# A change to a kernel

A Trainium2 kernel in Tile. Each change is traced through the code before it is run; then its result is given, and at the end why.

## The inputs

From the reference program:

~~~python
kernel_name = 'mk_gps_d1_gnn_r8_8fad8c'
~~~

The reference program's inputs, by name, type and shape:

~~~text
x: float32 [6250, 256]
src: int32 [200000]
dst: int32 [200000]
L0_gnn_W0: float32 [256, 256]
L0_gnn_att_src0: float32 [4, 64]
L0_gnn_att_dst0: float32 [4, 64]
L0_gnn_bias0: float32 [256]
L0_gnn_ln_g0: float32 [256]
L0_gnn_ln_b0: float32 [256]
L0_gnn_W1: float32 [256, 256]
L0_gnn_att_src1: float32 [4, 64]
L0_gnn_att_dst1: float32 [4, 64]
L0_gnn_bias1: float32 [256]
L0_gnn_ln_g1: float32 [256]
L0_gnn_ln_b1: float32 [256]
L0_gnn_W2: float32 [256, 256]
L0_gnn_att_src2: float32 [1, 256]
L0_gnn_att_dst2: float32 [1, 256]
L0_gnn_bias2: float32 [256]
L0_gnn_ln_g2: float32 [256]
L0_gnn_ln_b2: float32 [256]
L0_mix_Wqkv: float32 [768, 256]
L0_mix_ln1_g: float32 [256]
L0_mix_ln1_b: float32 [256]
L0_mix_W1: float32 [256, 256]
L0_mix_b1: float32 [256]
L0_mix_W2: float32 [256, 256]
L0_mix_b2: float32 [256]
L0_mix_ln2_g: float32 [256]
L0_mix_ln2_b: float32 [256]
L0_ffn_gamma: float32 [256]
L0_ffn_beta: float32 [256]
L0_ffn_Wr: float32 [256, 8]
L0_ffn_br: float32 [8]
L0_ffn_W1: float32 [8, 256, 512]
L0_ffn_b1: float32 [8, 512]
L0_ffn_W2: float32 [8, 512, 256]
L0_ffn_b2: float32 [8, 256]
~~~

## The kernel

This version passes the check below. Parts that the changes do not touch are left out, as marked.

~~~python
from contextlib import ExitStack
import concourse.bass as bass
import concourse.tile as tile
from concourse import mybir
from concourse._compat import with_exitstack
F32 = mybir.dt.float32
BF16 = mybir.dt.bfloat16
I32 = mybir.dt.int32
AF = mybir.ActivationFunctionType
OP = mybir.AluOpType
AX = mybir.AxisListType
PS = bass.MemoryType.PSUM
P = 128
N = 6250
NB = 49
NE = 200000
SP = 125
SC = 1600
JB = 13
ROWS = JB * P
SU = 31
NS = 52
NT = NS * SU
SUB = 8
HALF = 16
PAD_DST = 8192
C = 256
HEADS = 4
E = 8
HID = 512
LOW = -1e30
SLOPE = 0.2
LN_EPS = 1e-5
GRP = 4
def counting_sort(tc, pools, consts, key, n_bins, pay, out_rows, tag):
    nc = tc.nc
    sp, psum = pools
    cnt = sp.tile([SP, n_bins], F32, name=f"cnt{tag}")
    junk = sp.tile([SP, SC], F32, name="sort_scan")
    for k in range(n_bins):
        nc.vector.tensor_scalar(junk, key, float(k), None, op0=OP.is_equal, op1=OP.add,
                                accum_out=cnt[:, k:k + 1])
    p_tot = psum.tile([SP, P], F32, name="p_sort")
    nc.tensor.matmul(p_tot[:, :n_bins], consts["ones"][:SP, :SP], cnt, start=True, stop=True)
    tot = sp.tile([SP, n_bins], F32, name=f"tot{tag}")
    nc.vector.tensor_copy(tot, p_tot[:, :n_bins])
    end = sp.tile([SP, n_bins], F32, name=f"end{tag}")
    nc.vector.tensor_tensor_scan(end, tot, tot, 0.0, op0=OP.add, op1=OP.max)
    off = sp.tile([SP, n_bins], F32, name=f"off{tag}")
    nc.vector.tensor_sub(off, end, tot)
    p_base = psum.tile([SP, P], F32, name="p_sort")
    nc.tensor.matmul(p_base[:, :n_bins], consts["before"][:SP, :SP], cnt, start=True, stop=True)
    nc.vector.tensor_add(off, off, p_base[:, :n_bins])
    pos = sp.tile([SP, SC], F32, name="sort_pos")
    nc.vector.memset(pos, 0.0)
    for k in range(n_bins):
        mask = sp.tile([SP, SC], F32, name="sort_mask")
        nc.vector.tensor_scalar(mask, key, float(k), None, op0=OP.is_equal)
        run = sp.tile([SP, SC], F32, name="sort_scan")
        nc.vector.tensor_tensor_scan(run, mask, mask, off[:, k:k + 1], op0=OP.add, op1=OP.max)
        nc.vector.copy_predicated(pos, mask.bitcast(I32), run)
    pos_i = sp.tile([SP, SC], I32, name="sort_pos_i")
    nc.vector.tensor_scalar(pos_i, pos, -1.0, None, op0=OP.add)
    group = f"scatter{tag}"
    for c in range(SC):
        st = nc.gpsimd.indirect_dma_start(
            out=out_rows, out_offset=bass.IndirectOffsetOnAxis(ap=pos_i[:, c:c + 1], axis=0),
            in_=pay[:, c, :], in_offset=None)
        if c:
            tc.declare_no_dep(st.ins, group=group, reason="no two edges have one place")
        tc.add_to_no_dep_group(group, st.ins)
def sort_edges(tc, consts, src, dst, rows2, by_lo, by_node, flat):
    nc = tc.nc
    with tc.tile_pool(name="sort", bufs=1) as sp, \
            tc.tile_pool(name="sort_ps", bufs=1, space=PS) as sps:
        pay = sp.tile([SP, SC, 2], I32, name="pay")
        for i, a in enumerate((src, dst)):
            col = sp.tile([SP, SC], I32, name="key_i")
            nc.sync.dma_start(col, a.rearrange("(p e) -> p e", e=SC))
            nc.vector.tensor_copy(pay[:, :, i], col)
        key = sp.tile([SP, SC], F32, name="key")
        for tag, rows in (("_lo", by_lo), ("_hi", by_node)):
            if tag == "_hi":
                pay = sp.tile([SP, SC, 2], I32, name="pay")
                nc.sync.dma_start(pay, by_lo.rearrange("(p c) t -> p c t", p=SP))
            key_i = sp.tile([SP, SC], I32, name="key_i")
# ... lines 87 to 92 left out
        pay = sp.tile([SP, SC, 2], I32, name="pay")
        nc.sync.dma_start(pay, by_node.rearrange("(p c) t -> p c t", p=SP))
        for i in range(2):
            col = sp.tile([SP, SC], I32, name="key_i")
# ... lines 97 to 99 left out
def edge_rows(tc, rows2, src, dst):
    nc = tc.nc
    full = NE // P
    for i, a in enumerate((src, dst)):
        nc.sync.dma_start(rows2[0:full, i, :], a[0:full * P].rearrange("(r e) -> r e", e=P))
        nc.sync.dma_start(rows2[full:full + 1, i, 0:NE - full * P],
                          a[full * P:NE].rearrange("(o e) -> o e", o=1))
def unordered(tc, tmp, psum, consts, dst):
    nc = tc.nc
    d = tmp.tile([SP, SC + 1], I32, name="ord_d")
# ... lines 110 to 113 left out
    fall = tmp.tile([SP, SC], F32, name="ord_f")
    nc.vector.tensor_tensor(fall, d[:, 1:], d[:, :SC], op=OP.is_lt)
    s = tmp.tile([SP, 1], F32, name="ord_s")
    nc.vector.tensor_reduce(s, fall, axis=AX.X, op=OP.add)
    pt = psum.tile([P, 512], F32, name="ps_a")
    nc.tensor.matmul(pt[:1, :1], s, consts["ones"][:SP, 0:1], start=True, stop=True)
    n = tmp.tile([1, 1], I32, name="ord_n")
    nc.vector.tensor_copy(n, pt[:1, :1])
    return n
def make_consts(tc, cp):
    nc = tc.nc
    consts = {}
    d = cp.tile([P, P], F32, name="d")
# ... lines 127 to 129 left out
    for name, op in (("ident", OP.is_equal), ("before", OP.is_gt)):
        t = cp.tile([P, P], F32, name=name)
        nc.vector.tensor_scalar(t, d, 0.0, None, op0=op)
        consts[name] = t
    ones = cp.tile([P, P], F32, name="ones")
    nc.vector.memset(ones, 1.0)
    lane = cp.tile([P, P], F32, name="lane")
    nc.gpsimd.iota(lane, pattern=[[1, P]], base=0, channel_multiplier=0,
                   allow_small_or_imprecise_dtypes=True)
    pidx = cp.tile([P, 1], F32, name="pidx")
# ... lines 140 to 143 left out
    hrow = cp.tile([HEADS, hs], F32, name="hrow")
    a = cp.tile([HEADS, hs], F32, name="hrow_a")
# ... lines 146 to 148 left out
    nc.vector.scalar_tensor_tensor(hrow, a, float(SU), hrow, op0=OP.is_lt, op1=OP.mult)
    hcol = cp.tile([P, HEADS], F32, name="hcol")
    b = cp.tile([P, HEADS], F32, name="hcol_a")
# ... lines 152 to 154 left out
    nc.vector.scalar_tensor_tensor(hcol, b, float(SU), hcol, op0=OP.is_lt, op1=OP.mult)
    cmask = cp.tile([P, SU], F32, name="cmask")
# ... lines 157 to 162 left out
def make_plan(tc, kp, tmp, psum, consts, rows2, cut_rows, lane_rows, joins):
# ... lines 164 to 167 left out
    def small(shape, name, dt=F32):
        return tmp.tile(shape, dt, name=name)
    last_i = small([P, JB, 1], "last_i", I32)
    nc.sync.dma_start(last_i, rows2.rearrange("(p j) s e -> p j s e", j=JB)[:, :, 1, P - 1:])
    last = small([P, JB], "last")
# ... lines 173 to 178 left out
                            th[:, :, None].to_broadcast([P, nth, JB]), op=OP.is_lt)
    nbelow = small([P, nth], "nbelow")
    nc.vector.tensor_reduce(nbelow, below, axis=AX.X, op=OP.add)
    pt = psum.tile([P, 512], F32, name="ps_a")
    nc.tensor.matmul(pt[:nth, :1], nbelow, ones[:, 0:1], start=True, stop=True)
    kc = small([nth, 1], "kc")
    nc.vector.tensor_copy(kc, pt[:nth, :1])
    kci = small([nth, 1], "kci", I32)
    nc.vector.tensor_copy(kci, kc)
    table = rows2.rearrange("r s e -> r (s e)")
    drow = small([nth, 2 * P], "drow", I32)
    nc.gpsimd.indirect_dma_start(out=drow, out_offset=None, in_=table,
                                 in_offset=bass.IndirectOffsetOnAxis(ap=kci[:, 0:1], axis=0))
    drf = small([nth, P], "drf")
    nc.vector.tensor_copy(drf, drow[:, P:])
    thp = small([nth, 1], "thp")
    nc.vector.tensor_scalar(thp, pidx[:nth], float(P), None, op0=OP.mult)
    junk = small([nth, P], "junk")
    cnt = small([nth, 1], "cnt")
    nc.vector.tensor_scalar(junk, drf, thp, None, op0=OP.is_lt, op1=OP.add, accum_out=cnt)
    start = small([nth, 1], "start")
    nc.vector.scalar_tensor_tensor(start, kc, float(P), cnt, op0=OP.mult, op1=OP.add)
    nextm = small([P, P], "nextm")
    nc.vector.tensor_scalar(nextm, d, -1.0, None, op0=OP.is_equal)
    pt = psum.tile([P, 512], F32, name="ps_a")
    nc.tensor.matmul(pt[:NB, :1], nextm[:nth, :NB], start, start=True, stop=True)
    stop = small([NB, 1], "stop")
    nc.vector.tensor_copy(stop, pt[:NB, :1])
    kf_i, kl_i = small([NB, 1], "kf_i", I32), small([NB, 1], "kl_i", I32)
    nc.vector.tensor_copy(kf_i, start[:NB])
    nc.vector.tensor_scalar(kf_i, kf_i, 7, None, op0=OP.logical_shift_right)
    nc.vector.tensor_scalar(kl_i, stop, 127.0, None, op0=OP.add)
    nc.vector.tensor_scalar(kl_i, kl_i, 7, None, op0=OP.logical_shift_right)
    kf, nk, some = small([NB, 1], "kf"), small([NB, 1], "nk"), small([NB, 1], "some")
    nc.vector.tensor_copy(kf, kf_i)
    nc.vector.tensor_copy(nk, kl_i)
    nc.vector.tensor_sub(nk, nk, kf)
    nc.vector.tensor_tensor(some, stop, start[:NB], op=OP.is_gt)
    nc.vector.tensor_mul(nk, nk, some)
    pt = psum.tile([P, 512], F32, name="ps_a")
    nc.tensor.matmul(pt[:NB, :1], consts["before"][:NB, :NB], nk, start=True, stop=True)
    s0, s1 = small([NB, 1], "s0"), small([NB, 1], "s1")
    nc.vector.tensor_copy(s0, pt[:NB, :1])
    nc.vector.tensor_add(s1, s0, nk)
    ob = small([NB, 2], "ob")
    nc.vector.tensor_sub(ob[:, 0:1], kf, s0)
    nc.vector.tensor_copy(ob[:, 1:2], pidx[:NB])
    it = small([NB, ROWS], "it")
    nc.gpsimd.iota(it, pattern=[[1, ROWS]], base=0, channel_multiplier=0,
                   allow_small_or_imprecise_dtypes=True)
    ge = small([NB, ROWS], "ge")
    nc.vector.tensor_scalar(ge, it, s0, None, op0=OP.is_ge)
    oh = small([NB, ROWS], "oh")
    nc.vector.scalar_tensor_tensor(oh, it, s1, ge, op0=OP.is_lt, op1=OP.mult)
    q["block_hot"] = kp.tile([NB, ROWS], BF16, name="block_hot")
    nc.vector.tensor_copy(q["block_hot"], oh)
    pt = psum.tile([P, 512], F32, name="ps_a")
    for j in range(JB):
        nc.tensor.matmul(pt[:, j * 2:j * 2 + 2], oh[:, j * P:(j + 1) * P], ob, start=True,
                         stop=True)
    kb = small([P, JB, 2], "kb")
    nc.vector.tensor_copy(kb.rearrange("p j t -> p (j t)"), pt[:, :2 * JB])
    tt = small([P, JB], "tt")
    nc.gpsimd.iota(tt, pattern=[[P, JB]], base=0, channel_multiplier=1,
                   allow_small_or_imprecise_dtypes=True)
    kt = small([P, JB], "kt", I32)
    nc.vector.tensor_add(kt, tt, kb[:, :, 0])
    r = small([P, JB, 2 * P], "r", I32)
    for j in range(JB):
        nc.gpsimd.indirect_dma_start(
            out=r[:, j, :], out_offset=None, in_=table,
            in_offset=bass.IndirectOffsetOnAxis(ap=kt[:, j:j + 1], axis=0))
    src, dst = small([P, JB, P], "src_r"), small([P, JB, P], "dst_r")
    nc.vector.tensor_copy(src, r[:, :, :P])
    nc.vector.tensor_copy(dst, r[:, :, P:])
    base = small([P, JB], "base")
    nc.vector.tensor_scalar(base, kb[:, :, 1], float(-P), None, op0=OP.mult)
    lane = small([P, JB, P], "lane_r")
    nc.vector.tensor_tensor(lane, dst, base[:, :, None].to_broadcast([P, JB, P]), op=OP.add)
# ... lines 258 to 267 left out
    nc.sync.dma_start(cut_rows.rearrange("(j p) e -> p j e", p=P), cut)
    q["cut_rows"], q["joins"] = cut_rows, joins
    first, last = small([P, JB], "first_d"), small([P, JB], "last_d")
    nc.vector.tensor_copy(first, dst[:, :, 0])
    nc.vector.tensor_copy(last, dst[:, :, P - 1])
    after = small([P, JB], "after")
    nc.vector.memset(after, -1.0)
    nc.vector.tensor_copy(after[:, :JB - 1], first[:, 1:])
    corner = small([P, P], "corner")
    nc.vector.tensor_scalar(corner, d, float(P - 1), None, op0=OP.is_equal)
    pt = psum.tile([P, 512], F32, name="ps_a")
    nc.tensor.matmul(pt[:, :JB], nextm, first, start=True, stop=False)
    nc.tensor.matmul(pt[:, :JB], corner, after, start=False, stop=True)
    goes_on = small([P, JB], "goes_on")
    nc.vector.tensor_tensor(goes_on, last, pt[:, :JB], op=OP.is_equal)
    nc.vector.tensor_scalar(turn[:, :, P - 1], goes_on, -1.0, 1.0, op0=OP.mult, op1=OP.add)
    for name, x, dt in (("src", src, I32), ("lane", lane, BF16), ("turn", turn, BF16)):
        out = kp.tile([P, ROWS], dt, name=f"{name}_c")
        for j0 in range(0, JB, GRP):
            n = min(GRP, JB - j0)
            pt = psum.tile([P, GRP * P], F32, name="ps_t")
            for j in range(n):
                nc.tensor.transpose(pt[:, j * P:(j + 1) * P], x[:, j0 + j, :], consts["ident"])
            nc.scalar.copy(out[:, j0 * P:(j0 + n) * P], pt[:, :n * P])
        q[name] = out
    rows = {}
    for name, x in (("f", first), ("l", last)):
        rep = small([P, JB, HEADS], f"rep_{name}")
        nc.vector.tensor_copy(rep, x[:, :, None].to_broadcast([P, JB, HEADS]))
        out = small([HEADS, ROWS], f"row_{name}")
        for j0 in range(0, JB, GRP):
            n = min(GRP, JB - j0)
            pt = psum.tile([P, GRP * P], F32, name="ps_t")
            for j in range(n):
                nc.tensor.matmul(pt[:HEADS, j * P:(j + 1) * P], rep[:, j0 + j, :],
                                 consts["ident"], start=True, stop=True)
            nc.vector.tensor_copy(out[:, j0 * P:(j0 + n) * P], pt[:HEADS, :n * P])
        rows[name] = out
    b4 = small([NB, HEADS], "b4")
    nc.vector.tensor_copy(b4, pidx[:NB].to_broadcast([NB, HEADS]))
    blk = small([HEADS, ROWS], "row_b")
    w = ROWS // 4
    for i in range(4):
        pt = psum.tile([P, 512], F32, name="ps_a")
        nc.tensor.matmul(pt[:HEADS, :w], b4, oh[:, i * w:(i + 1) * w], start=True, stop=True)
        nc.vector.tensor_copy(blk[:, i * w:(i + 1) * w], pt[:HEADS, :w])
    blk_of = kp.tile([1, NT], I32, name="blk_of")
    nc.vector.tensor_copy(blk_of, blk[0:1, :NT])
    q["blk_of"] = blk_of
    join = small([HEADS, ROWS + 1], "row_j")
    nc.vector.memset(join, 0.0)
    nc.vector.tensor_tensor(join[:, 1:ROWS], rows["f"][:, 1:], rows["l"][:, :ROWS - 1],
                            op=OP.is_equal)
    one = small([HEADS, ROWS], "row_1")
    nc.vector.tensor_tensor(one, rows["f"], rows["l"], op=OP.is_equal)
    for k, (name, x) in enumerate((("join", None), ("cut_f", join[:, :ROWS]),
                                   ("cut_b", join[:, 1:]))):
        src1 = join
        if x is not None:
            src1 = small([HEADS, ROWS], "row_x")
            nc.vector.tensor_mul(src1, one, x)
        out = small(list(src1.shape), f"{name}_row", BF16)
        nc.vector.tensor_scalar(out, src1, -1.0, -LOW, op0=OP.add, op1=OP.mult)
        nc.sync.dma_start(joins[k:k + 1, :src1.shape[1]], out[0:1])
    st = small([1, 2, NS], "st")
    nc.vector.scalar_tensor_tensor(st[:, 0, :], blk[0:1, 0:NT:SU], float(-P),
                                   rows["f"][0:1, 0:NT:SU], op0=OP.mult, op1=OP.add)
    nc.vector.tensor_copy(st[:, 1, :], join[0:1, 0:NT:SU])
    pt = psum.tile([P, 512], F32, name="ps_a")
    nc.tensor.matmul(pt[:, :2 * NS], ones[0:1, :], st.rearrange("o a s -> o (a s)"), start=True,
                     stop=True)
    jn = small([P, NS], "jn")
    nc.vector.tensor_copy(jn, pt[:, NS:2 * NS])
    star = kp.tile([P, NS], F32, name="star")
    nc.vector.scalar_tensor_tensor(star, pt[:, :NS], pidx, jn, op0=OP.is_equal, op1=OP.mult)
    q["star"] = star
    return q
def leaky(nc, out, x):
    nc.vector.scalar_tensor_tensor(out, x, SLOPE, x, op0=OP.mult, op1=OP.max)
def sum_messages(tc, pools, consts, q, node_rows, adn, h, acc):
    nc = tc.nc
    lp, gp, hp, tp, wk, pmp, exp_, smp = pools
    d1 = C // h + 1
    body = h * d1
    W = body + h
    hs = h * SU
    blk_of, cmask = q["blk_of"], consts["cmask"][:hs]
    hcol, hrow = consts["hcol"][:hs, :h], consts["hrow"][:h, :hs]
    adt = lp.tile([NB, 2 * h, 3, P], BF16, name="adt")
    for k0 in range(0, 2 * h, GRP):
        n = min(GRP, 2 * h - k0)
        pt = pmp.tile([P, GRP, P], F32, name="pm")
        for k in range(n):
            nc.tensor.transpose(pt[:NB, k, :], adn[:, :, k0 + k], consts["ident"])
        for j in range(3):
            nc.vector.tensor_copy(adt[:, k0:k0 + n, j, :], pt[:NB, :n, :])
            if j < 2:
                nc.vector.tensor_tensor(pt[:NB, :n, :], pt[:NB, :n, :],
                                        adt[:, k0:k0 + n, j, :], op=OP.subtract)
    subs = [(i, min(SUB, SU - i)) for i in range(0, SU, SUB)]
    run = lp.tile([HEADS, 1], F32, name="run0")
    nc.vector.memset(run, LOW)
    run = run[:h]
    def gather(s):
        g = []
        for c0, n in subs:
            t = gp.tile([P, SUB, W], F32, name="g")
            for c in range(n):
                i = s * SU + c0 + c
                nc.gpsimd.indirect_dma_start(
                    out=t[:, c, :], out_offset=None, in_=node_rows,
                    in_offset=bass.IndirectOffsetOnAxis(ap=q["src"][:, i:i + 1], axis=0))
            g.append(t)
        return g
    def spread(s):
        i0 = s * SU
        adc = wk.tile([P, 2 * h, 3, SU], BF16, name="adc")
        for k0 in (0, h):
            pt = smp.tile([P, 3 * h, SU], F32, name="sm")
            for k in range(3 * h):
                nc.tensor.matmul(pt[:, k, :], adt[:, k0 + k // 3, k % 3, :],
                                 q["block_hot"][:, i0:i0 + SU], start=True, stop=True)
            nc.scalar.copy(adc[:, k0:k0 + h].rearrange("p k j c -> p (k j) c"), pt)
        ex = exp_.tile([P, 2, 512], F32, name="ex")
        part = [ex[:, j, :HALF * 6 * h].rearrange("p (c k j) -> p c k j", k=2 * h, j=3)
                for j in range(2)]
        hots = []
        for c0, n in subs:
            hot_t = tp.tile([P, SUB, P], BF16, name="hot_t")
            nc.sync.dma_start(hot_t[:, :n], bass.AP(
                tensor=q["lane_rows"].tensor, offset=q["lane_rows"].offset + (i0 + c0) * P,
                ap=[[0, P], [P, n], [1, P]]))
            nc.vector.tensor_scalar(hot_t[:, :n], hot_t[:, :n], consts["pidx"], None,
                                    op0=OP.is_equal)
            for k in range(n):
                c = c0 + k
                nc.tensor.matmul(part[c // HALF][:, c % HALF], hot_t[:, k, :], adc[:, :, :, c],
                                 start=True, stop=True)
            hot = hp.tile([P, SUB, P], F32, name="hot")
            nc.vector.tensor_tensor(
                hot[:, :n], consts["lane"][:, None, :].to_broadcast([P, n, P]),
                q["lane"][:, i0 + c0:i0 + c0 + n, None].to_broadcast([P, n, P]), op=OP.is_equal)
            hots.append(hot)
        exs = wk.tile([P, 2 * h, SU], F32, name="exs")
        for j, c0 in enumerate(range(0, SU, HALF)):
            n = min(HALF, SU - c0)
            nc.vector.tensor_reduce(exs[:, :, c0:c0 + n].rearrange("p k c -> p c k"),
                                    part[j][:, :n], axis=AX.X, op=OP.add)
        return hots, exs, adc
    def weights(s, g, exs, adc, run, before):
        i0 = s * SU
        asc = wk.tile([P, h, SU], F32, name="asc")
        with ExitStack() as behind:
            if before is not None:
                behind.enter_context(tc.issue_after(before))
            for (c0, n), t in zip(subs, g):
                nc.scalar.copy(asc[:, :, c0:c0 + n].rearrange("p h c -> p c h"),
                               t[:, :n, body:])
        amx = wk.tile([P, h, SU], F32, name="amx")
        nc.vector.tensor_tensor(amx, asc, exs[:, :h, :], op=OP.max)
        at = smp.tile([P, P], F32, name="sm")
        nc.tensor.transpose(at[:hs, :], amx.rearrange("p h c -> p (h c)"), consts["ident"])
        cut = wk.tile([P, P + 1], BF16, name="cut")
        nc.sync.dma_start(cut[:hs], bass.AP(
            tensor=q["cut_rows"].tensor, offset=q["cut_rows"].offset + i0 * (P + 1),
            ap=[[0, h], [P + 1, SU], [1, P + 1]]))
        cut = cut[:hs]
        joins = wk.tile([HEADS, 3, SU + 1], BF16, name="joins")
        nc.sync.dma_start(joins[:h], bass.AP(
            tensor=q["joins"].tensor, offset=q["joins"].offset + i0,
            ap=[[0, h], [ROWS + 1, 3], [1, SU + 1]]))
        f = wk.tile([P, P], F32, name="mx_f")
        b = wk.tile([P, P], F32, name="mx_b")
        nc.vector.tensor_tensor_scan(f[:hs], cut[:, :P], at[:hs], LOW, op0=OP.add, op1=OP.max)
        nc.vector.tensor_tensor_scan(b[:hs, ::-1], cut[:, P:0:-1], at[:hs, ::-1], LOW,
                                     op0=OP.add, op1=OP.max)
        ends = wk.tile([P, 2, SU], F32, name="ends")
        nc.vector.tensor_scalar(ends[:hs, 0, :], cmask, f[:hs, P - 1:], None, op0=OP.mult)
        nc.vector.tensor_scalar(ends[:hs, 1, :], cmask, b[:hs, 0:1], None, op0=OP.mult)
        pe = smp.tile([P, 2, SU], F32, name="sm")
        nc.tensor.matmul(pe[:h], hcol, ends[:hs], start=True, stop=True)
        rf = wk.tile([HEADS, SU + 1], F32, name="rf")
        rb = wk.tile([HEADS, SU + 1], F32, name="rb")
        nc.vector.tensor_copy(rf[:h, 0:1], run)
        nc.vector.memset(rb[:h, SU:], LOW)
        nc.vector.tensor_tensor_scan(rf[:h, 1:], joins[:h, 1, :SU], pe[:h, 0, :],
                                     rf[:h, 0:1], op0=OP.add, op1=OP.max)
        nc.vector.tensor_tensor_scan(rb[:h, SU - 1::-1] if SU > 1 else rb[:h, 0:1],
                                     joins[:h, 2, SU - 1::-1], pe[:h, 1, ::-1],
                                     LOW, op0=OP.add, op1=OP.max)
        cf = wk.tile([HEADS, 2, SU], F32, name="cf")
        nc.vector.tensor_tensor(cf[:h, 0, :], rf[:h, :SU], joins[:h, 0, :SU], op=OP.add)
        nc.vector.tensor_tensor(cf[:h, 1, :], rb[:h, 1:], joins[:h, 0, 1:],
                                op=OP.add)
        pc = smp.tile([P, 2, SU], F32, name="sm")
        nc.tensor.matmul(pc[:hs], hrow, cf[:h], start=True, stop=True)
        pick = wk.tile([P, 2, SU], F32, name="pick")
        nc.vector.tensor_tensor(pick[:hs], pc[:hs],
                                cmask[:, None, :].to_broadcast([hs, 2, SU]), op=OP.mult)
        carry = wk.tile([P, 2], F32, name="carry")
        nc.vector.tensor_reduce(carry[:hs], pick[:hs], axis=AX.X, op=OP.add)
        f = wk.tile([P, P], F32, name="mx_f")
        nc.vector.tensor_tensor_scan(f[:hs], cut[:, :P], at[:hs], carry[:hs, 0:1], op0=OP.add,
                                     op1=OP.max)
        m = wk.tile([P, P], F32, name="mx_b")
        nc.vector.tensor_tensor_scan(m[:hs, ::-1], cut[:, P:0:-1], f[:hs, ::-1],
                                     carry[:hs, 1:2], op0=OP.add, op1=OP.max)
        mt = smp.tile([P, h, SU], F32, name="sm")
        nc.tensor.transpose(mt.rearrange("p h c -> p (h c)"), m[:hs, :],
                            consts["ident"][:hs, :hs])
        on = wk.tile([HEADS, 2, HEADS], F32, name="on")
        nc.vector.tensor_scalar(on[:h, 0, :h], consts["ident"][:h, :h], run, None, op0=OP.mult)
        new = wk.tile([P, HEADS], F32, name="new")
        nc.vector.tensor_scalar(new[:hs, :h], hcol, m[:hs, 0:1], None, op0=OP.mult)
        nc.vector.tensor_scalar(new[:hs, :h], new[:hs, :h], cmask[:, 0:1], None, op0=OP.mult)
        po = smp.tile([P, 2, HEADS], F32, name="sm")
        nc.tensor.matmul(po[:, 0, :h], consts["ones"][:h, :], on[:h, 0, :h], start=True,
                         stop=True)
        nc.tensor.matmul(po[:, 1, :h], consts["ones"][:hs, :], new[:hs, :h], start=True,
                         stop=True)
        dsc = wk.tile([P, h], F32, name="dsc")
        nc.vector.tensor_reduce(dsc, adc[:, h:, :, 0], axis=AX.X, op=OP.add)
        fo = wk.tile([P, 2, h], F32, name="fo")
        nc.vector.tensor_tensor(fo, po[:, :, :h], dsc[:, None, :].to_broadcast([P, 2, h]),
                                op=OP.add)
        leaky(nc, fo, fo)
        fac = wk.tile([P, h], F32, name="fac")
        nc.vector.tensor_sub(fac, fo[:, 0, :], fo[:, 1, :])
        nc.vector.tensor_scalar(fac, fac, q["star"][:, s:s + 1], None, op0=OP.mult)
        nc.scalar.activation(fac, fac, AF.Exp)
        u = wk.tile([P, 2, h, SU], F32, name="u")
        nc.vector.tensor_add(u[:, 0], asc, exs[:, h:, :])
        nc.vector.tensor_tensor(u[:, 1], mt, exs[:, h:, :], op=OP.add)
        leaky(nc, u, u)
        w = wk.tile([P, h, SU], F32, name="w")
        nc.vector.tensor_sub(w, u[:, 0], u[:, 1])
        nc.scalar.activation(w, w, AF.Exp)
        up = wk.tile([P, h, SU], F32, name="up")
        nc.vector.tensor_tensor(up, mt, exs[:, :h, :], op=OP.subtract)
        for (c0, n), t in zip(subs, g):
            nc.vector.tensor_tensor(
                t[:, :n, body:], up[:, :, c0:c0 + n].rearrange("p h c -> p c h"),
                q["turn"][:, i0 + c0:i0 + c0 + n, None].to_broadcast([P, n, h]), op=OP.mult)
        return w, fac, rf[:h, SU:]
    def add_up(s, g, hots, w, fac):
        i0 = s * SU
        for (c0, n), t, hot in zip(subs, g, hots):
            for k0 in range(0, n, GRP):
                m = min(GRP, n - k0)
                half = m // 2 if h > 1 else 0
                if half:
                    nc.vector.tensor_tensor(
                        t[:, k0:k0 + half, :body].rearrange("p c (h d) -> p c h d", h=h),
                        t[:, k0:k0 + half, :body].rearrange("p c (h d) -> p c h d", h=h),
                        w[:, :, c0 + k0:c0 + k0 + half].rearrange("p h c -> p c h")[
                            :, :, :, None].to_broadcast([P, half, h, d1]), op=OP.mult)
                for k in range(k0 + half, k0 + m):
                    for j in range(h):
                        x = t[:, k, j * d1:(j + 1) * d1]
                        last = nc.scalar.activation(x, x, AF.Copy,
                                                    scale=w[:, j, c0 + k:c0 + k + 1])
                i = i0 + c0 + k0
                _, blk = nc.values_load_multi_w_load_instructions(
                    blk_of[0:1, i:i + m], engines=(mybir.EngineType.DVE,), min_val=0,
                    max_val=NB - 1,
                    skip_runtime_bounds_check_because="blocks are counted from 0 to NB - 1")
                for k in range(m):
                    if c0 + k0 + k == 0:
                        at = acc[:, bass.ds(blk[0], 1), :body].rearrange(
                            "p b (h d) -> p (b h) d", h=h)
                        nc.vector.tensor_tensor(at, at, fac[:, :, None].to_broadcast([P, h, d1]),
                                                op=OP.mult)
                    pm = pmp.tile([P, W], F32, name="pm")
                    nc.tensor.matmul(pm, hot[:, k0 + k, :], t[:, k0 + k, :], start=True,
                                     stop=True)
                    at = acc[:, bass.ds(blk[k], 1)].rearrange("p b w -> p (b w)")
                    nc.vector.tensor_tensor(at, at, pm, op=OP.add)
        return last.ins
    before = None
    for s in range(NS):
        g = gather(s)
        hots, exs, adc = spread(s)
        w, fac, run = weights(s, g, exs, adc, run, before)
        before = add_up(s, g, hots, w, fac)
def layer_norm(tc, sm, consts, x, n, out=None, keep=None):
    nc = tc.nc
    out = x if out is None else out
    st = sm.tile([P, GRP, 6], F32, name="st")
    mv, rs = keep or (sm.tile([P, GRP, 2], F32, name="mv"), sm.tile([P, GRP], F32, name="rs"))
    for i in range(n):
        nc.vector.bn_stats(st[:, i, :], x[:, i, :])
        nc.vector.bn_aggr(mv[:, i, :], st[:, i, :])
    nc.scalar.activation(rs[:, :n], mv[:, :n, 1], AF.Sqrt, bias=consts["eps"])
    nc.vector.reciprocal(rs[:, :n], rs[:, :n])
    for i in range(n):
        nc.vector.tensor_scalar(out[:, i, :], x[:, i, :], mv[:, i, 0:1], rs[:, i:i + 1],
                                op0=OP.subtract, op1=OP.mult)
def row(tc, x, v, n, op):
    tc.nc.vector.tensor_tensor(x, x, v[:, None, :].to_broadcast([P, n, C]), op=op)
def transposed(tc, psum, consts, x, n, out):
    nc = tc.nc
    for k in range(2):
        pt = psum.tile([P, GRP * P], F32, name="ps_t")
        for i in range(n):
            nc.tensor.transpose(pt[:, i * P:(i + 1) * P], x[:, i, k * P:(k + 1) * P],
                                consts["ident"])
        nc.scalar.copy(out[:, k, :n * P], pt[:, :n * P])
def project(tc, wk, psum, xt, n, wx, h, node_rows, adn, t0):
    nc = tc.nc
    d = C // h
    body = C + h
    r = wk.tile([P, GRP, body + h], F32, name="r")
    rb = r[:, :, :body].rearrange("p n (h d) -> p n h d", h=h)
    nc.vector.memset(rb[:, :n, :, d:], 1.0)
    for i in range(n):
        pt = psum.tile([P, 512], F32, name="ps_a")
# ... lines 584 to 591 left out
def load_rows(tc, pool, src, t0, n, name):
    nc = tc.nc
    x = pool.tile([P, GRP, C], F32, name=name)
    full = min(n, src.shape[0] // P - t0)
    if full:
        nc.sync.dma_start(x[:, :full], src[t0 * P:(t0 + full) * P, :].rearrange(
            "(n p) c -> p n c", p=P))
    for i in range(full, n):
        left = src.shape[0] - (t0 + i) * P
        nc.vector.memset(x[:, i, :], 0.0)
        nc.sync.dma_start(x[:left, i, :], src[(t0 + i) * P:, :])
    return x
def store_rows(tc, dst, x, t0, n):
    nc = tc.nc
    full = min(n, dst.shape[0] // P - t0)
    if full:
        nc.sync.dma_start(dst[t0 * P:(t0 + full) * P, :].rearrange("(n p) c -> p n c", p=P),
                          x[:, :full])
    for i in range(full, n):
        left = dst.shape[0] - (t0 + i) * P
        nc.sync.dma_start(dst[(t0 + i) * P:, :], x[:left, i, :])
def groups():
    return [(t0, min(GRP, NB - t0)) for t0 in range(0, NB, GRP)]
def across(tc, pool, v, name, width=C):
    t = pool.tile([P, width], F32, name=name)
    tc.nc.sync.dma_start(t, bass.AP(tensor=v.tensor, offset=v.offset, ap=[[0, P], [1, width]]))
    return t
def gat_weights(tc, pool, tmp, psum, w, w_t, att_src, att_dst, h, name):
    nc = tc.nc
    d = C // h
    wx = pool.tile([P, 2, C + 2 * h], F32, name=name)
    nc.sync.dma_start(wx[:, :, :C], w.rearrange("(k p) o -> p k o", p=P))
    wt = tmp.tile([P, 2, C], F32, name="wt")
    nc.sync.dma_start(wt, w_t.rearrange("(k p) o -> p k o", p=P))
    att = tmp.tile([P, 2, 2 * HEADS], F32, name="att_w")
# ... lines 627 to 633 left out
    for k in range(2):
        pt = psum.tile([P, 512], F32, name="ps_a")
# ... lines 636 to 640 left out
def elu1(tc, wk, p, out, name):
    nc = tc.nc
    low = wk.tile(list(p.shape), F32, name=name)
    nc.vector.tensor_scalar(low, p, 0.0, None, op0=OP.min)
    nc.scalar.activation(low, low, AF.Exp)
    nc.vector.scalar_tensor_tensor(out, p, 0.0, low, op0=OP.max, op1=OP.add)
def linear_attention(tc, i, consts, wx0, node_rows0, adn0, res):
    nc = tc.nc
    with tc.tile_pool(name="mix", bufs=1) as mp, \
            tc.tile_pool(name="mix_small", bufs=3) as sm, \
            tc.tile_pool(name="mix_psum", bufs=2, space=PS) as psum:
        xnt = mp.tile([P, 2, NB * P], F32, name="xnt")
        mean = mp.tile([P, NB, 2], F32, name="mean")
        rstd = mp.tile([P, NB], F32, name="rstd")
        wqkv = mp.tile([P, 2, 3 * C], F32, name="wqkv")
        nc.sync.dma_start(wqkv, i["L0_mix_Wqkv_t"].rearrange("(k p) o -> p k o", p=P))
        w1 = mp.tile([P, 2, C], F32, name="w1")
        nc.sync.dma_start(w1, i["L0_mix_W1_t"].rearrange("(k p) o -> p k o", p=P))
        w2 = mp.tile([P, 2, C], F32, name="w2")
        nc.sync.dma_start(w2, i["L0_mix_W2_t"].rearrange("(k p) o -> p k o", p=P))
        b1 = mp.tile([P, 2], F32, name="b1")
# ... lines 662 to 665 left out
        kvm = mp.tile([P, 2, P + 4], F32, name="kvm")
        with tc.tile_pool(name="mix_wk", bufs=2) as wk, \
                tc.tile_pool(name="mix_kv", bufs=1, space=PS) as sps:
            pkv = [sps.tile([P, P + 1], F32, name=f"pkv{j}") for j in range(2)]
            for t0, n in groups():
# ... lines 671 to 676 left out
                for t in range(n):
                    m = min(P, N - (t0 + t) * P)
                    pt = psum.tile([P, 512], F32, name="ps_a")
# ... lines 680 to 682 left out
                    key = wk.tile([P, C], F32, name="key1")
                    elu1(tc, wk, pt[:, :C], key, "low_k")
                    val = wk.tile([P, 2, P + 1], F32, name="val1")
# ... lines 686 to 696 left out
        with tc.tile_pool(name="mix_wk2", bufs=2) as wk, \
                tc.tile_pool(name="mix_ps", bufs=2, space=PS) as mps:
            for t0, n in groups():
                w = n * P
                xt = xnt[:, :, t0 * P:(t0 + n) * P]
                qt = wk.tile([P, 2, GRP * P], F32, name="qt")
                for j in range(2):
                    pt = mps.tile([P, 512], F32, name="ps_q")
# ... lines 705 to 709 left out
                a = wk.tile([P, GRP, C], F32, name="mix_a")
                for t in range(n):
                    pt = mps.tile([P, 2, P + 4], F32, name="ps_n")
# ... lines 713 to 715 left out
                    z = sm.tile([P, 2, 4], F32, name="z")
# ... lines 717 to 723 left out
                    xn = wk.tile([P, C], F32, name="xn")
# ... lines 725 to 731 left out
                at = wk.tile([P, 2, GRP * P], F32, name="mix_at")
                transposed(tc, psum, consts, a, n, at)
                ht = wk.tile([P, 2, GRP * P], F32, name="mix_ht")
                for j in range(2):
                    pt = mps.tile([P, 512], F32, name="ps_q")
                    for k in range(2):
                        nc.tensor.matmul(pt[:, :w], w1[:, k, j * P:(j + 1) * P], at[:, k, :w],
                                         start=(k == 0), stop=(k == 1))
                    nc.scalar.activation(ht[:, j, :w], pt[:, :w], AF.Gelu, bias=b1[:, j:j + 1])
                row(tc, a[:, :n], b2, n, OP.add)
                for t in range(n):
                    pt = psum.tile([P, 512], F32, name="ps_a")
# ... lines 744 to 753 left out
def graph_block(ctx, tc, i, out):
    nc = tc.nc
    cp = ctx.enter_context(tc.tile_pool(name="consts", bufs=1))
    dp = ctx.enter_context(tc.tile_pool(name="dram", bufs=1, space=bass.MemoryType.DRAM))
    consts = make_consts(tc, cp)
    eps = cp.tile([P, 1], F32, name="eps")
# ... lines 760 to 763 left out
    for l, h in enumerate(heads):
        node_rows.append(dp.tile([NB * P, C + 2 * h], F32, name=f"node_rows{l}"))
        adn.append(cp.tile([P, NB, 2 * h], F32, name=f"adn{l}"))
        hid.append(dp.tile([NB * P, C], F32, name=f"hid{l}"))
    res = dp.tile([NB * P, C], F32, name="res")
    rows2 = dp.tile([ROWS, 2, P], I32, name="rows2")
    by_lo = dp.tile([NE, 2], I32, name="by_lo")
    by_node = dp.tile([NE, 2], I32, name="by_node")
    flat = [dp.tile([NE], I32, name=f"flat{k}") for k in range(2)]
    cut_rows = dp.tile([ROWS, P + 1], BF16, name="cut_rows")
    lane_rows = dp.tile([ROWS, P], BF16, name="lane_rows")
    joins = dp.tile([3, ROWS + 1], BF16, name="joins")
    with tc.tile_pool(name="ord", bufs=1) as tmp, \
            tc.tile_pool(name="ord_ps", bufs=2, space=PS) as psum:
        fill = tmp.tile([ROWS - NE // P, 2, P], I32, name="fill")
# ... lines 779 to 782 left out
        n = unordered(tc, tmp, psum, consts, i["dst"])
        falls = nc.values_load(n[0:1, 0:1], min_val=0, max_val=NE)
    with tc.If(falls > 0):
        sort_edges(tc, consts, i["src"], i["dst"], rows2, by_lo, by_node, flat)
    wx = []
    with tc.tile_pool(name="gat_tmp", bufs=2) as tmp, \
            tc.tile_pool(name="gat_ps", bufs=2, space=PS) as psum:
# ... lines 790 to 793 left out
    kp = kp_ctx.enter_context(tc.tile_pool(name="plan", bufs=1, side="right"))
    with tc.tile_pool(name="plan_tmp", bufs=1) as tmp, \
            tc.tile_pool(name="plan_ps", bufs=2, space=PS) as psum:
        q = make_plan(tc, kp, tmp, psum, consts, rows2, cut_rows, lane_rows, joins)
    linear_attention(tc, i, consts, wx[0], node_rows[0], adn[0], res)
    for l, h in enumerate(heads):
        d = C // h
        body = C + h
        W = body + h
        layer_ctx = ExitStack()
        ap = layer_ctx.enter_context(tc.tile_pool(name="acc", bufs=1))
        acc = ap.tile([P, NB, W], F32, name="acc")
        nc.vector.memset(acc, 0.0)
        with tc.tile_pool(name="lay", bufs=1) as lp, \
                tc.tile_pool(name="rows", bufs=8) as gp, \
                tc.tile_pool(name="hots", bufs=4) as hp, \
                tc.tile_pool(name="hots_t", bufs=3) as tp, \
                tc.tile_pool(name="scores", bufs=2) as wk, \
                tc.tile_pool(name="pm", bufs=4, space=PS) as pmp, \
                tc.tile_pool(name="ex", bufs=1, space=PS) as exp_, \
                tc.tile_pool(name="smp", bufs=2, space=PS) as smp:
            sum_messages(tc, (lp, gp, hp, tp, wk, pmp, exp_, smp), consts, q, node_rows[l],
                         adn[l], h, acc)
        if l == 2:
            kp_ctx.close()
            fw = load_moe(tc, layer_ctx.enter_context(tc.tile_pool(name="moe", bufs=1)), i)
# ... lines 820 to 822 left out
        u = ap.tile([P, 2, NB, h], F32, name="own_u")
        nc.vector.tensor_add(u[:, 1], own, acc[:, :, body:])
        nc.vector.tensor_add(u[:, 1], u[:, 1], dsc)
        nc.vector.tensor_add(u[:, 0], own, dsc)
        leaky(nc, u, u)
        ws = ap.tile([P, NB, h], F32, name="own_w")
        nc.vector.tensor_sub(ws, u[:, 0], u[:, 1])
        nc.scalar.activation(ws, ws, AF.Exp)
        rz = ap.tile([P, NB, h], F32, name="rz")
        accv = acc[:, :, :body].rearrange("p b (h d) -> p b h d", h=h)
        nc.vector.tensor_tensor(rz, accv[:, :, :, d], ws, op=OP.add)
        nc.vector.tensor_scalar(rz, rz, 1e-16, None, op0=OP.add)
        nc.vector.reciprocal(rz, rz)
        with tc.tile_pool(name="nodes", bufs=2) as wk, \
                tc.tile_pool(name="small", bufs=3) as sm, \
                tc.tile_pool(name="psum", bufs=2, space=PS) as psum, \
                tc.tile_pool(name="nodes_ps", bufs=2, space=PS) as nps:
            for t0, n in groups():
                x = wk.tile([P, GRP, W], F32, name="self")
                nc.sync.dma_start(x[:, :n], node_rows[l][t0 * P:(t0 + n) * P, :].rearrange(
                    "(n p) w -> p n w", p=P))
                o = wk.tile([P, GRP, C], F32, name="o")
# ... lines 845 to 860 left out
                if l < 2:
                    store_rows(tc, hid[l], o, t0, n)
                    ot = wk.tile([P, 2, GRP * P], F32, name="ot")
# ... lines 864 to 872 left out
def load_moe(tc, pool, i):
    nc = tc.nc
    f = {}
    f["w1"] = pool.tile([P, E * 2, HID], F32, name="moe_w1")
    nc.sync.dma_start(f["w1"], i["L0_ffn_W1"].rearrange("e (k p) h -> p (e k) h", p=P))
    f["w2"] = pool.tile([P, E * 4, C], F32, name="moe_w2")
    nc.sync.dma_start(f["w2"], i["L0_ffn_W2"].rearrange("e (k p) h -> p (e k) h", p=P))
    f["b1"] = pool.tile([P, E * 4], F32, name="moe_b1")
    nc.sync.dma_start(f["b1"], i["L0_ffn_b1"].rearrange("e (k p) -> p (e k)", p=P))
    f["b2"] = pool.tile([E, C], F32, name="moe_b2")
    nc.sync.dma_start(f["b2"], i["L0_ffn_b2"])
    f["wr"] = pool.tile([P, 2, E], F32, name="moe_wr")
# ... lines 885 to 889 left out
def route(tc, sm, psum, consts, f, xt, t, out):
    nc = tc.nc
    pt = psum.tile([P, 512], F32, name="ps_a")
# ... lines 893 to 895 left out
    lg = sm.tile([P, E], F32, name="lg")
    nc.vector.tensor_add(lg, pt[:, :E], f["br"])
    top = sm.tile([P, 8], F32, name="top")
    nc.vector.max(top, lg)
    at = sm.tile([P, 8], mybir.dt.uint32, name="at")
    nc.vector.max_index(at, top, lg)
    at_f = sm.tile([P, 8], F32, name="at_f")
    nc.vector.tensor_copy(at_f, at)
    p = sm.tile([P, 2], F32, name="p")
    nc.vector.tensor_sub(p[:, 1:2], top[:, 1:2], top[:, 0:1])
# ... lines 906 to 911 left out
    second = sm.tile([P, E], F32, name="second")
    nc.vector.tensor_scalar(second, lane, at_f[:, 1:2], p[:, 1:2], op0=OP.is_equal, op1=OP.mult)
    nc.vector.tensor_add(out, out, second)
def experts(tc, wk, sm, psum, nps, consts, f, y, n):
    nc = tc.nc
    w = n * P
    x = wk.tile([P, GRP, C], F32, name="moe_x")
# ... lines 919 to 922 left out
    xt = wk.tile([P, 2, GRP * P], F32, name="moe_xt")
    transposed(tc, psum, consts, x, n, xt)
    share = wk.tile([P, GRP, E], F32, name="share")
    for t in range(n):
        route(tc, sm, psum, consts, f, xt, t, share[:, t, :])
        pt = psum.tile([P, GRP * P], F32, name="ps_t")
        nc.tensor.transpose(pt[:E, :P], share[:, t, :], consts["ident"])
        st = sm.tile([E, P], F32, name="share_t")
        nc.vector.tensor_copy(st, pt[:E, :P])
        pb = psum.tile([P, 512], F32, name="ps_a")
        nc.tensor.matmul(pb[:, :C], st, f["b2"], start=True, stop=True)
        nc.vector.tensor_add(y[:, t, :], y[:, t, :], pb[:, :C])
    for e in range(E):
        h = wk.tile([P, 4, GRP * P], F32, name="moe_h")
        for j in range(4):
            ph = nps.tile([P, 512], F32, name="ph")
# ... lines 939 to 943 left out
        for t in range(n):
            py = nps.tile([P, C], F32, name="py")
# ... lines 946 to 950 left out
_GNN = [f"L0_gnn_{v}{l}" for l in range(3)
        for v in ("W", "att_src", "att_dst", "bias", "ln_g", "ln_b")]
_MIX = [f"L0_mix_{v}" for v in ("ln1_g", "ln1_b", "b1", "b2", "ln2_g", "ln2_b")]
_FFN = [f"L0_ffn_{v}" for v in ("gamma", "beta", "Wr", "br", "W1", "b1", "W2", "b2")]
_INS = ["x", "src", "dst", *_GNN, *_MIX, *_FFN]
_TRANSPOSED = ["L0_gnn_W0", "L0_gnn_W1", "L0_gnn_W2", "L0_mix_Wqkv", "L0_mix_W1", "L0_mix_W2"]
_OUTS = [((N, C), "float32")]
def kernel(**inputs):
    import numpy as _np
    import concourse.bacc as _bacc
    import concourse.tile as _tile
    from concourse import mybir as _mybir
    from concourse.bass_utils import run_bass_kernel_spmd as _run
    nc = _bacc.Bacc("TRN2", target_bir_lowering=False, num_devices=1)
    given = {name: _np.ascontiguousarray(inputs[name]) for name in _INS}
# ... lines 966 to 968 left out
    for name, a in given.items():
        arrays[f"in_{name}_dram"] = a
        args[name] = nc.dram_tensor(f"in_{name}_dram", a.shape, _mybir.dt.from_np(a.dtype),
                                    kind="ExternalInput").ap()
    outs = [nc.dram_tensor(f"out_{n}_dram", shape, _mybir.dt.from_np(_np.dtype(dtype)),
                           kind="ExternalOutput").ap() for n, (shape, dtype) in enumerate(_OUTS)]
    with _tile.TileContext(nc) as tc:
        graph_block(tc, args, *outs)
# ... lines 977 to 979 left out
~~~

## The check

Each version is built for the chip and then run in the instruction-level simulator with its race detector on. The run must end, and the outputs must be finite and agree with the reference within bounds. A version can fail by a data race, a semaphore race, a deadlock, NaN or inf, wrong values, a read of memory that it has not written, or a refusal by the build. The simulator fills memory that was never written with NaN and refuses most reads of bytes that still belong to an earlier tile. Tile gives a tile its slot at its first write; tiles of one tag take their slots in the order in which the code first writes them, while other ready work may be reordered; a deadlock over slots is found when the kernel is built.

## Change 1, to the kernel above

~~~diff
--- before.py
+++ after.py
@@ -18,7 +18,7 @@
 SC = 1600
 JB = 13
 ROWS = JB * P
-SU = 31
+SU = 32
 NS = 52
 NT = NS * SU
 SUB = 8
@@ -215,6 +215,11 @@
     nc.vector.tensor_sub(nk, nk, kf)
     nc.vector.tensor_tensor(some, stop, start[:NB], op=OP.is_gt)
     nc.vector.tensor_mul(nk, nk, some)
+    odd_i, odd = small([NB, 1], "odd_i", I32), small([NB, 1], "odd")
+    nc.vector.tensor_copy(odd_i, nk)
+    nc.vector.tensor_scalar(odd_i, odd_i, 1, None, op0=OP.bitwise_and)
+    nc.vector.tensor_copy(odd, odd_i)
+    nc.vector.tensor_add(nk, nk, odd)
     pt = psum.tile([P, 512], F32, name="ps_a")
     nc.tensor.matmul(pt[:NB, :1], consts["before"][:NB, :NB], nk, start=True, stop=True)
     s0, s1 = small([NB, 1], "s0"), small([NB, 1], "s1")
@@ -311,8 +316,8 @@
         pt = psum.tile([P, 512], F32, name="ps_a")
         nc.tensor.matmul(pt[:HEADS, :w], b4, oh[:, i * w:(i + 1) * w], start=True, stop=True)
         nc.vector.tensor_copy(blk[:, i * w:(i + 1) * w], pt[:HEADS, :w])
-    blk_of = kp.tile([1, NT], I32, name="blk_of")
-    nc.vector.tensor_copy(blk_of, blk[0:1, :NT])
+    blk_of = kp.tile([1, NT // 2], I32, name="blk_of")
+    nc.vector.tensor_copy(blk_of, blk[0:1, 0:NT:2])
     q["blk_of"] = blk_of
     join = small([HEADS, ROWS + 1], "row_j")
     nc.vector.memset(join, 0.0)
@@ -512,6 +517,11 @@
     def add_up(s, g, hots, w, fac):
         i0 = s * SU
         for (c0, n), t, hot in zip(subs, g, hots):
+            i = (i0 + c0) // 2
+            _, blk = nc.values_load_multi_w_load_instructions(
+                blk_of[0:1, i:i + n // 2], engines=(mybir.EngineType.DVE,), min_val=0,
+                max_val=NB - 1,
+                skip_runtime_bounds_check_because="blocks are counted from 0 to NB - 1")
             for k0 in range(0, n, GRP):
                 m = min(GRP, n - k0)
                 half = m // 2 if h > 1 else 0
@@ -526,21 +536,17 @@
                         x = t[:, k, j * d1:(j + 1) * d1]
                         last = nc.scalar.activation(x, x, AF.Copy,
                                                     scale=w[:, j, c0 + k:c0 + k + 1])
-                i = i0 + c0 + k0
-                _, blk = nc.values_load_multi_w_load_instructions(
-                    blk_of[0:1, i:i + m], engines=(mybir.EngineType.DVE,), min_val=0,
-                    max_val=NB - 1,
-                    skip_runtime_bounds_check_because="blocks are counted from 0 to NB - 1")
-                for k in range(m):
+                for k in range(0, m, 2):
                     if c0 + k0 + k == 0:
                         at = acc[:, bass.ds(blk[0], 1), :body].rearrange(
                             "p b (h d) -> p (b h) d", h=h)
                         nc.vector.tensor_tensor(at, at, fac[:, :, None].to_broadcast([P, h, d1]),
                                                 op=OP.mult)
                     pm = pmp.tile([P, W], F32, name="pm")
-                    nc.tensor.matmul(pm, hot[:, k0 + k, :], t[:, k0 + k, :], start=True,
-                                     stop=True)
-                    at = acc[:, bass.ds(blk[k], 1)].rearrange("p b w -> p (b w)")
+                    for j in range(2):
+                        nc.tensor.matmul(pm, hot[:, k0 + k + j, :], t[:, k0 + k + j, :],
+                                         start=(j == 0), stop=(j == 1))
+                    at = acc[:, bass.ds(blk[(k0 + k) // 2], 1)].rearrange("p b w -> p (b w)")
                     nc.vector.tensor_tensor(at, at, pm, op=OP.add)
         return last.ins
     before = None
~~~

### Trace

1. The diff, in order.
- `SU` goes from 31 to 32. NT becomes 52*32 = 1664 = ROWS, and hs for h=4 becomes 128. Every slice made with `i0 = s * SU` moves.
- `make_plan` gets `odd_i` and `odd`, and `nk` is rounded up to even.
- `blk_of` shrinks to NT//2 = 832 entries, one per pair of rows.
- `add_up` loads block registers once per sub-group, `n // 2` of them.
- The inner loop steps by 2. Two matmuls fill one `pm`, and one add goes to `acc`.

2. New integer code. `odd_i` is written by a copy from `nk`, then `bitwise_and` with 1 on int32, then copied to float `odd` and added. In raw-bit mode AND is exact, and the counts are far below 2^24. Both names are written before they are read, and all operands are [49,1] in SBUF. This closes.

3. Does the padded row count fit? 200000/128 = 1562.5, so there are 1563 data rows. At most 48 of them are shared between blocks, giving 1611. Rounding adds at most 49, giving 1660, and 1664 slots exist. `kt` for a pad row is kf + nk_old = kl, at most 1563, inside the 1664 table rows. Trailing rows have `ob` product 0, so kt = t ≤ 1663. This closes by the numbers.

4. Does a pad row add edges twice? It holds table row kl, whose destinations all lie at or beyond the next block's first node, or are PAD_DST = 8192. Its lane is dst − 128b ≥ 128, so `hot` against lanes 0..127 is zero, and bf16 rounding of such a value cannot go below 128. The `w` factor stays finite because u[:,1] carries the maximum. The contribution is zero.

5. Does a pad row disturb the maxima? Take a block whose last row is unshared: pad row kl is followed by the same row kl for block b+1. `join` is true only when all 128 edges go to one node. The duplicate then carries that node's own scores, with exs = 0 giving at most a floor of 0 in `amx`. The later use of m − own stays consistent for any upper bound. With a shared row, the next row's first node belongs to block b and no join arises. At a step start, s*32 is even while pad rows sit at odd positions, so `star` never names a pad row. If the row before it was a pad, the rescaled acc entries are still 0. Values hold.

6. Pairs. Every s0 is a sum of even counts, so rows 2i and 2i+1 share a block, the trailing ones reading 0. `subs` is (0,8), (8,8), (16,8), (24,8), so n//2 = 4. First trip: i=0, reads 0:4. Middle, s=26, c0=8: i=420, reads 420:424. Last, s=51, c0=24: i=828, reads 828:832, the end of the tile. For k0=4, k=2 the register is blk[3]. In range.

7. Accumulation. `start=(j == 0), stop=(j == 1)` runs two matmuls into one [128,264] fp32 tile, 1056 bytes, one bank. The Trainium skill's PSUM page says the first matmul clears the has_written bits and the next accumulates. No other group opens in that bank, since each live `pm` has its own bank. The vector add reads `pm` after both, ordered by Tile's tracked dependency. This closes.

8. PSUM sizes. `sm` in `spread` is 12*32*4 = 1536 bytes. `part` uses 16*24 = 384 of 512 floats, and c=31 goes to part[1], index 15. `mt` is [128,4,32], 512 bytes. Banks: 4 + 2 + 2 = 8. The transpose of `m[:hs]` uses a full 128x128 identity. SBUF growth is small, and `blk_of` shrinks by more than 3 KB. The fill lines of `hrow`, `hcol` and `cmask` are partly left out and carry no finding.

9. DRAM windows at the new last trip, i0 = 51*32 = 1632. `cut_rows` reads rows 1632..1663 of 1664, all written. `lane_rows` has the same row range. `joins` is read with `ap=[[0, h], [ROWS + 1, 3], [1, SU + 1]]`, hence columns 1632..1664 of all three rows, within the allocation of 1665. Who writes column 1664?

10. The writer is `nc.sync.dma_start(joins[k:k + 1, :src1.shape[1]], out[0:1])`. For k=0, `src1 = join` is 1665 wide, so column 1664 is written. For k=1 and k=2, `src1 = small([HEADS, ROWS], "row_x")` is 1664 wide, so columns 0..1663 are written. `joins[1,1664]` and `joins[2,1664]` have no printed writer. Before the change the last window began at 51*31 = 1581 and ended at column 1612, so the gap was never reached.

11. Does compute use those two cells? The scans take `joins[:h, 1, :SU]` and `joins[:h, 2, SU - 1::-1]`, local columns 0..31, and only row 0 is read at column 32. The NaN would not reach the output. The DMA nonetheless reads unwritten DRAM bytes into SBUF, which the check names as a failure. Short left-out runs in `make_plan` and `graph_block` could hold a fill of `joins`, but none is printed.

12. Weighing. The pairing, the parity and the PSUM group all hold. The one fault is certain on every schedule: the load of `joins` at s=51 touches two elements never written. The forecast is a read of unwritten memory. The remaining doubt is whether a plain copy of unused cells is caught.

Verdict before the run: it reads memory that it has not written, or goes out of bounds (chance of passing: 30 in 100).

### Result

The version produced NaN or inf.

~~~text
NonfiniteError: joins_106 has 8 nan elements, 2.0202020202020203%
~~~

## Trying a fix

Steps 9 to 11 found this fault. `joins_106` is the DRAM tile `joins`, read by the [4, 3, 33] window load at s=51: 396 elements, of which 8, four heads in rows 1 and 2 at DRAM column 1664, are NaN, or 2.02 percent. A repair has to write `joins[1:3, 1664]`; doing it at the writer keeps the window's single load.

~~~diff
--- before.py
+++ after.py
@@ -330,6 +330,7 @@
         src1 = join
         if x is not None:
-            src1 = small([HEADS, ROWS], "row_x")
-            nc.vector.tensor_mul(src1, one, x)
+            src1 = small([HEADS, ROWS + 1], "row_x")
+            nc.vector.memset(src1, 0.0)
+            nc.vector.tensor_mul(src1[:, :ROWS], one, x)
         out = small(list(src1.shape), f"{name}_row", BF16)
         nc.vector.tensor_scalar(out, src1, -1.0, -LOW, op0=OP.add, op1=OP.mult)
~~~

All three stores now cover 1665 columns, so the last window meets only written cells; column 1664 of rows 1 and 2 holds -1e30 and no scan reads it. `row_x` grows by one float and two bf16 rows by one element each, a small addition to the `plan_tmp` pool. The remaining risk is a later fault, in the values of padded rows or in the one-head layer, that the NaN hid. The pairing arithmetic and banks hold on recount. Chance of passing: 88 in 100.

The patched version passed the check.

The pass confirms that the two unwritten cells were the only thing the check objected to; the patched version was not run on a chip. The patch writes the cells, but no scan reads them, so the program computes the same values with and without it: the patch only quiets the check. Writing them was not the only repair, as the try had it: a separate load that takes only `SU` columns of rows 1 and 2 would leave them unread. The patch gives up nothing of the change; its memset covers all of `src1` where the last column would do. That some layer has one head, as the forecast says, can be read from the printed shape [1, 256] of `L0_gnn_att_src2`, though the line that sets `heads` is left out. No other printed place needs mending.

## Why change 1 failed

Under this check a load from a DRAM tile may take only cells that some store has filled, and in DRAM the allocated width of `joins` does not show the stored width of each row. The `SU + 1` window looks one column past its step. With SU = 31 the last window ended at column 1612, which protected the same lines.

By the code, the unwritten cells feed nothing and lie inside the allocation, so only the checker objects. The failing version was not run on a chip.

The trace in hindsight. Steps 9 and 10 decided it, and they hold. The message classes the fault as NaN in the DRAM tile `joins` that the load reads, where the trace spoke of a read of unwritten memory; the cells are the same.

Step 5 is incomplete. It treats the join after a pad row, but not the one from a shared row kl-1 into its pad kl, which can be true when a node of the next block straddles them. The patched version keeps that, and it passed.

The result settles two doubts: a copy of unused NaN cells is caught, and no left-out line of `make_plan` or `graph_block` filled column 1664 of row 1 or of row 2 (steps 11 and 12).

To carry over. When a tiling constant grows until the last window ends exactly at the padded size, check windows that read one element past the tile, such as `SU + 1`, against the width that each row's writer really stores, row by row.
